# Re-staggering the transposes and input projections beside the recurrent scan, on the tensor engine's feed and the vector engine's drain order

A Trainium2 kernel in raw Bass, reviewed for correctness before it was run.

## The reference

~~~python
import numpy as np
import jax
import jax.numpy as jnp
def _softmax(x, axis=-1):
    return jax.nn.softmax(x, axis=axis)
def _gelu(x):
    return jax.nn.gelu(x, approximate=True)
def _silu(x):
    return jax.nn.silu(x)
def _sigmoid(x):
    return jax.nn.sigmoid(x)
def _layernorm(x, axis=-1, eps=1e-05):
    m = jnp.mean(x, axis=axis, keepdims=True)
    v = jnp.var(x, axis=axis, keepdims=True)
    return (x - m) / jnp.sqrt(v + eps)
def _scatter_add(tgt, idx, src, axis=0):
    return tgt.at[idx].add(src)
def _segment_sum(src, seg, n):
    return jax.ops.segment_sum(src, seg, n)
kernel_name = 'mk_seq_postln_d1_jaxref_r4_c9e7ab'
def setup_inputs(seed: int=0):
    np.random.seed(seed)
    _w = jnp.asarray
    def _L0_attn_setup():
        import jax, jax.numpy as jnp
        import numpy as np
        B, T, D_MODEL, D_STATE = (8, 512, 256, 64)
        key = jax.random.key(seed)
        ks = jax.random.split(key, 11)
        def lecun(k, shape):
            fan_in = shape[0]
            return jax.random.normal(k, shape, jnp.float32) / jnp.sqrt(jnp.float32(fan_in))
        return {'x': jax.random.normal(ks[0], (B, T, D_MODEL), jnp.float32), 'W_in': lecun(ks[1], (D_MODEL, D_STATE)), 'b_in': jnp.zeros((D_STATE,), jnp.float32), 'W_gate': lecun(ks[2], (D_MODEL, D_MODEL)), 'b_gate': jnp.zeros((D_MODEL,), jnp.float32), 'A': lecun(ks[3], (D_STATE, D_STATE)), 'Bm': lecun(ks[4], (D_STATE, D_STATE)), 'C': lecun(ks[5], (D_MODEL, D_STATE)), 'D': lecun(ks[6], (D_MODEL, D_STATE)), 'W_out': lecun(ks[7], (D_MODEL, D_MODEL)), 'b_out': jnp.zeros((D_MODEL,), jnp.float32)}
    _L0_attn_in = _L0_attn_setup()
    def _L0_ffn_setup():
        import jax, jax.numpy as jnp
        import numpy as np
        def _binarize(w):
            alpha = jax.lax.stop_gradient(jnp.mean(jnp.abs(w), axis=1, keepdims=True))
            bw = alpha * jnp.sign(w)
            return w + jax.lax.stop_gradient(bw - w)
        key = jax.random.key(seed)
        k1, k2, k3, k4, k5 = jax.random.split(key, 5)
        D, H = (256, 1024)
        x = jax.random.normal(k1, (64, 196, D), dtype=jnp.float32)
        w1 = jax.random.normal(k2, (H, D), dtype=jnp.float32) * 0.02
        b1 = jax.random.normal(k3, (H,), dtype=jnp.float32) * 0.02
        w2 = jax.random.normal(k4, (D, H), dtype=jnp.float32) * 0.02
        b2 = jax.random.normal(k5, (D,), dtype=jnp.float32) * 0.02
        return {'x': x, 'w1': w1, 'b1': b1, 'w2': w2, 'b2': b2}
    _L0_ffn_in = _L0_ffn_setup()
    _d = {'L0_attn_x': _L0_attn_in['x'], 'L0_attn_W_in': _L0_attn_in['W_in'], 'L0_attn_b_in': _L0_attn_in['b_in'], 'L0_attn_W_gate': _L0_attn_in['W_gate'], 'L0_attn_b_gate': _L0_attn_in['b_gate'], 'L0_attn_A': _L0_attn_in['A'], 'L0_attn_Bm': _L0_attn_in['Bm'], 'L0_attn_C': _L0_attn_in['C'], 'L0_attn_D': _L0_attn_in['D'], 'L0_attn_W_out': _L0_attn_in['W_out'], 'L0_attn_b_out': _L0_attn_in['b_out'], 'L0_ffn_w1': _L0_ffn_in['w1'], 'L0_ffn_b1': _L0_ffn_in['b1'], 'L0_ffn_w2': _L0_ffn_in['w2'], 'L0_ffn_b2': _L0_ffn_in['b2']}
    _x0 = _d['L0_attn_x']
    _d['L0_attn_x'] = jax.random.normal(jax.random.fold_in(jax.random.key(seed), 1), (2, 4096, 256), dtype=_x0.dtype)
    del _x0
    return _d
def reference(L0_attn_x, L0_attn_W_in, L0_attn_b_in, L0_attn_W_gate, L0_attn_b_gate, L0_attn_A, L0_attn_Bm, L0_attn_C, L0_attn_D, L0_attn_W_out, L0_attn_b_out, L0_ffn_w1, L0_ffn_b1, L0_ffn_w2, L0_ffn_b2):
    def _L0_attn_ref(x, W_in, b_in, W_gate, b_gate, A, Bm, C, D, W_out, b_out):
        import jax, jax.numpy as jnp
        import numpy as np
        B, T, D_MODEL, D_STATE = (8, 512, 256, 64)
        b, t, d_model = x.shape
        d_state = A.shape[0]
        u = x @ W_in + b_in
        g = jax.nn.sigmoid(x @ W_gate + b_gate)
        u_seq = jnp.swapaxes(u, 0, 1)
        g_seq = jnp.swapaxes(g, 0, 1)
        x_seq = jnp.swapaxes(x, 0, 1)
        def step(h_prev, inputs):
            u_t, g_t, x_t = inputs
            h_t = jnp.tanh(h_prev @ A + u_t @ Bm)
            y_t = h_t @ C.T + u_t @ D.T
            y_t = g_t * y_t + (1.0 - g_t) * x_t
            return (h_t, y_t)
        h0 = jnp.zeros((b, d_state), x.dtype)
        _, ys = jax.lax.scan(step, h0, xs=(u_seq, g_seq, x_seq))
        ys = jnp.swapaxes(ys, 0, 1)
        return ys @ W_out + b_out + x
    def _L0_ffn_ref(x, w1, b1, w2, b2):
        import jax, jax.numpy as jnp
        import numpy as np
        def _binarize(w):
            alpha = jax.lax.stop_gradient(jnp.mean(jnp.abs(w), axis=1, keepdims=True))
            bw = alpha * jnp.sign(w)
            return w + jax.lax.stop_gradient(bw - w)
        bw1 = _binarize(w1)
        h = jnp.einsum('bsd,hd->bsh', x, bw1) + b1
        h = jax.nn.gelu(h, approximate=False)
        bw2 = _binarize(w2)
        out = jnp.einsum('bsh,dh->bsd', h, bw2) + b2
        return out
    x = L0_attn_x
    x = _layernorm(x + _L0_attn_ref(x, L0_attn_W_in, L0_attn_b_in, L0_attn_W_gate, L0_attn_b_gate, L0_attn_A, L0_attn_Bm, L0_attn_C, L0_attn_D, L0_attn_W_out, L0_attn_b_out), axis=-1)
    x = _layernorm(x + _L0_ffn_ref(x, L0_ffn_w1, L0_ffn_b1, L0_ffn_w2, L0_ffn_b2), axis=-1)
    return x
_drawn_inputs = setup_inputs
def setup_inputs(seed=0):
    import zlib
    import numpy as np
    out = dict(_drawn_inputs(seed))
    spreads = {'L0_attn_b_in': (0.0, 0.52), 'L0_attn_b_gate': (0.0, 0.727), 'L0_attn_b_out': (0.0, 0.1)}
    factors = {'L0_ffn_b1': 8.0, 'L0_ffn_b2': 2.923}
    for name, (base, spread) in spreads.items():
        noise = np.random.default_rng([zlib.crc32(name.encode()), seed]).standard_normal(out[name].shape)
        drawn = base * np.exp(spread * noise) if base else spread * noise
        out[name] = jnp.asarray(drawn.astype(out[name].dtype))
    for name, factor in factors.items():
        out[name] = (out[name] * factor).astype(out[name].dtype)
    return out
~~~

## The kernel before

This version passed the check below.

Parts that the change does not touch are left out, as marked.

~~~python
from contextlib import ExitStack
import concourse.bass as bass
from concourse import mybir
F32 = mybir.dt.float32
F16 = mybir.dt.float16
F32R = mybir.dt.float32r
I32 = mybir.dt.int32
ALU = mybir.AluOpType
ACT = mybir.ActivationFunctionType
AX = mybir.AxisListType
P = 128
STEPS = 4
RING = 3
WARM = 40
LN_EPS = 1e-5
GUESS_TOLERANCE = 2.0 ** -18
X_SCALE = 1024.0
TOP = 2.0 ** 14
EXPONENT_BITS = 0x7F800000
def gated_rnn_ffn(nc, x, W_in, b_in, W_gate, b_gate, A, Bm, C, D, W_out, b_out, w1, b1, w2, b2, out):
    BATCH, T, DM = x.shape
    NS = A.shape[0]
    H = w1.shape[0]
    KD = DM // P
    HC = H // P
    CHUNKS = P // BATCH
    L = T // CHUNKS
    NB = L // STEPS
    N = STEPS * P
    T0 = L - WARM
    B0 = T0 // STEPS
    LATE = 5
    GATED = NB - LATE
    PREP = 10
    assert NS == 64 and KD == 2 and L % STEPS == 0 and T0 % STEPS == 0 and N == 512 and HC == 8
    assert (NB - 1 - B0) % RING == 0 and GATED == NB - B0 + 1
    x_rows = x.rearrange("b (c s) d -> (b c) s d", s=L)
    out_rows = out.rearrange("b (c s) d -> (b c) s d", s=L)
    with ExitStack() as ctx:
        def sb(name, shape, dt=F32):
            return ctx.enter_context(nc.sbuf_tensor(name, shape, dt))
        def sem(name):
            return ctx.enter_context(nc.semaphore(name))
# ... lines 44 to 67 left out
        with nc.sbuf_tensor("neg_w1", [P, HC, DM], F16) as neg_w1, nc.sbuf_tensor("x_load", [P, STEPS, DM], F32) as x_load:
# ... lines 69 to 78 left out
        bank = [ctx.enter_context(nc.psum_tensor(f"bank{i}", [P, N], F32)) for i in range(8)]
# ... lines 80 to 85 left out
        s_x0 = [sem(f"first_step_in{i}") for i in range(STEPS)]
        s_xin = [sem(f"x_block_in{i}") for i in range(RING)]
        s_const = sem("constants_ready")
        s_ident = sem("identity_steps")
# ... lines 90 to 148 left out
        s_st = sem("out_stored")
        def xrow_buf(slot):
            return gT[:, slot].rearrange("p k n -> p (k n)").rearrange("p (s d) -> p s d", d=DM)
        def rows_of(buf, n):
            return buf[:, n].rearrange("p k n -> p (k n)").rearrange("p (s d) -> p s d", d=DM)
        x1T = xT[:, :, :, :].rearrange("p b k n -> p b (k n)").bitcast(F16).rearrange(
            "p b (h s k r) -> p b h s k r", h=2, s=STEPS, k=KD)
        STAGED = 4
# ... lines 157 to 181 left out
        def _(sp):
            for s in range(STEPS):
                sp.dma_start(xrow_buf(0)[:, s, :], x_rows[:, T0 + s, :]).then_inc(s_x0[s], 16)
            for o in range(1, RING):
                sp.dma_start(xrow_buf(o), x_rows[:, T0 + o * STEPS:T0 + (o + 1) * STEPS, :]).then_inc(s_xin[o], 16)
            with sp.Fori(0, (NB - 1 - B0) // RING - 1) as i:
                for q in range(RING):
                    sp.wait_ge(s_xt, i * (RING * STEPS) + (q + 1) * STEPS)
                    sp.dma_start(xrow_buf(q), x_rows[:, bass.ds(i * (RING * STEPS) + (T0 + (RING + q) * STEPS), STEPS), :]
                                 ).then_inc(s_xin[q], 16)
            for o in range(NB - B0 - 1, NB):
                block_o = (B0 + o) % NB
                sp.wait_ge(s_xt, (o - RING + 1) * STEPS)
                sp.dma_start(xrow_buf(o % RING), x_rows[:, block_o * STEPS:(block_o + 1) * STEPS, :]
                             ).then_inc(s_xin[o % RING], 16)
            sp.dma_start(w1_stage, w1.rearrange("(p j) d -> p j d", j=HC)).then_inc(s_w12, 16)
            sp.dma_start(w2_stage, w2.rearrange("(k p) h -> p k h", p=P)).then_inc(s_w12, 16)
# ... lines 199 to 216 left out
        def _(pool):
# ... lines 218 to 244 left out
            def add_bias(n):
                apart(pool)
                pool.wait_ge(s_xl, n * 16 + 16)
                pool.tensor_tensor(x1_rows[:, :, :], x_load[:, :, :],
                                   half_b_out[:, None, :].broadcast_to([P, STEPS, DM]), ALU.add).then_inc(s_xb, 1)
            def residual(n):
                apart(pool)
                pool.wait_ge(s_x1, n * 2 + 2)
                pool.tensor_tensor(rows_of(gT, n), x1_rows[:, :, :],
                                   b2_row[:, None, :].broadcast_to([P, STEPS, DM]), ALU.add).then_inc(s_x1b, 1)
            def second_sum(n):
                apart(pool)
# ... lines 257 to 268 left out
            def iteration(n, stage_y, stage_a, final, align_next=True):
                if stage_y:
                    mix(n + 2)
                if final:
                    second_sum(n - 1)
                if stage_y and align_next:
                    align(n + 3, range(STEPS - 1))
                if stage_a:
                    first_rstd(n + 1, 0)
                if stage_y and align_next:
                    align(n + 3, (STEPS - 1,))
                if stage_a:
# ... lines 281 to 299 left out
            add_bias(1)
            iteration(0, True, True, False)
            with pool.Fori(1, NB - 3) as i:
                iteration(i, True, True, True)
            iteration(NB - 3, True, True, True, align_next=False)
            iteration(NB - 2, False, True, True)
            iteration(NB - 1, False, False, True)
            pool.wait_ge(s_fin, NB * 2 - 1)
            pool.wait_ge(s_x1b, NB)
# ... lines 309 to 315 left out
        def _(act):
# ... lines 317 to 325 left out
            with act.Fori(B0, NB) as j:
                for s in range(STEPS):
                    act.wait_ge(s_scan, j * STEPS + (s + 1 - T0))
                    nc.scalar.activation(hu[0:NS, bass.ds(j * STEPS + s + 1, 1), :],
                                         bank[6 + s % 2][0:NS, None, 0:P], ACT.Tanh).then_inc(s_h, 1)
            def gate(j, m):
                act.wait_ge(s_gmm, j * KD + m + 1)
                nc.scalar.activation(gT[:, j, m, :], bank[m][:, :], ACT.Sigmoid,
                                     bias=b_gate_col[:, m:m + 1]).then_inc(s_g, 1)
            def sweep1_block(j, second, first):
                for s in range(STEPS):
                    act.wait_ge(s_scan, j * STEPS + (WARM + s + 1))
                    nc.scalar.activation(hu[0:NS, bass.ds(j * STEPS + s + 1, 1), :],
                                         bank[6 + s % 2][0:NS, None, 0:P], ACT.Tanh).then_inc(s_h, 1)
                    if s == 0 and second is not None:
                        gate(second, 1)
                    if s == 2 and first is not None:
                        gate(first, 0)
            act.wait_ge(s_wb, 32)
            with act.Fori(0, B0 - 1) as j:
                sweep1_block(j, None, None)
            sweep1_block(B0 - 1, None, 0)
            with act.Fori(B0, NB) as j:
                sweep1_block(j, j - B0, j - (B0 - 1))
# ... lines 350 to 356 left out
            with act.If(differ):
                with act.Fori(0, CHUNKS) as r:
                    with act.Fori(0, L // 2) as j:
                        for s in range(2):
                            act.wait_ge(s_rscan, r * L + j * 2 + s + 1)
                            nc.scalar.activation(hu[0:NS, bass.ds(j * 2 + s + 1, 1), :],
                                                 bank[6 + s][0:NS, None, 0:P], ACT.Tanh).then_inc(s_rh, 1)
            def ys_high(n, m, first=False):
                act.wait_ge(s_ys, n * KD + m + 1)
                if m == 0 and not first:
                    act.wait_ge(s_omm, n * 2)
                nc.scalar.activation(ys_hi[:, m, :], gT[:, n, m, :], ACT.Copy).then_inc(s_yhi, 1)
            def x1_hi(n, pair):
                act.wait_ge(s_x1t, n * 2 + pair + 1)
                nc.scalar.activation(
                    x1T[:, n, 0, 2 * pair:2 * pair + 2].rearrange("p s k r -> p (s k r)"),
                    bank[6 + pair][:, :], ACT.Copy, scale=X_SCALE).then_inc(s_xhi, 1)
            def iteration(n, stage_y, stage_a, first=False):
                for c in range(HC):
                    act.wait_ge(s_f1, n * HC + c + 1)
                    if not (first and c < 2):
                        act.wait_ge(s_hlo, n * HC + c - 1)
                    nc.scalar.activation(g32[:, c % 2, :], bank[4 + c % 2][:, :], ACT.Gelu, bias=b1_col[:, c:c + 1],
                                         scale=alpha1[:, c:c + 1]).then_inc(s_gelu, 1)
                    act.wait_ge(s_gelu, n * HC + c + 1)
                    if not (first and c < 3):
                        act.wait_ge(s_f2, n * HC + c - 2 if c >= 3 else n * HC + (-1, 0, 0)[c])
                    nc.scalar.activation(hid[:, c % 3, 0, :], g32[:, c % 2, :], ACT.Copy,
                                         scale=hid_scale[:, 0:1]).then_inc(s_hhi, 1)
                    if stage_y and c == 2:
                        for m in range(KD):
                            ys_high(n + 2, m)
                    if stage_a and c in (5, 6):
                        x1_hi(n + 1, c - 5)
            for n in range(GATED + 2, NB):
                for m in range(KD):
                    gate(n, m)
                if n == GATED + 2:
                    for m in range(KD):
                        ys_high(0, m, first=True)
            for pair in range(2):
                x1_hi(0, pair)
            nc.scalar.activation(small[0:1, 29:30], ident[0:1, 0:1], ACT.Gelu)
            for m in range(KD):
                ys_high(1, m)
            act.wait_ge(s_scale, 1)
            iteration(0, True, True, first=True)
            with act.Fori(1, NB - 2) as i:
                iteration(i, True, True)
            iteration(NB - 2, False, True)
            iteration(NB - 1, False, False)
        @block.tensor
        def _(pe):
            def transpose_step(o, s, slot, wait_bank=True):
                if wait_bank:
                    pe.wait_ge(s_xtr, o * STEPS - STEPS + s + 1)
                for k in range(KD):
                    done = nc.tensor.transpose(bank[s][:, k * P:(k + 1) * P],
                                               xrow_buf(slot)[:, s, k * P:(k + 1) * P], ident[:, :])
                done.then_inc(s_xt, 1)
            def u_part(o, j, half, k, wait_bank=True):
                if k == 0:
                    pe.wait_ge(s_xtr, o * STEPS + 2 * half + 2)
                    if wait_bank:
                        pe.wait_ge(s_u, o * 2 - 2 + half + 1)
                done = nc.tensor.matmul(bank[4 + half][:, 0:N // 2], w_in[:, k, :],
                                        xT[:, j, k, half * (N // 2):(half + 1) * (N // 2)],
                                        start=(k == 0), stop=(k == KD - 1))
                if k == KD - 1:
                    done.then_inc(s_umm, 1)
            def scan_step(t, parity, done_sem):
                nc.tensor.matmul(bank[6 + parity][0:NS, 0:P], w_rec[:, :], hu[:, t, :],
                                 start=True, stop=True).then_inc(done_sem, 1)
            def arrived(o):
                return 16 * (o // RING + (1 if o % RING else 0))
            def feed(s, o, j, slot, slot2, loads2):
                if s == 0:
                    for tile in range(1, STEPS):
                        transpose_step(o, tile, slot)
                if s == 1:
                    u_part(o, j, 0, 0)
                if s == 2:
                    u_part(o, j, 0, 1)
                    u_part(o, j, 1, 0)
                if s == 3:
                    u_part(o, j, 1, 1)
                    if slot2 is not None:
                        pe.wait_ge(s_xin[slot2], loads2)
                        transpose_step(o + 1, 0, slot2)
            def keep_warm(products):
                for i in range(products):
                    nc.tensor.matmul(bank[7][:, 0:P], hu[0:NS, 0, :], hu[0:NS, 0, :], start=True, stop=True)
            pe.wait_ge(s_h0, 1)
            keep_warm(6)
            pe.wait_ge(s_const, 2)
            for half in range(2):
                for s in (2 * half, 2 * half + 1):
                    pe.wait_ge(s_x0[s], 16)
                    transpose_step(0, s, 0, wait_bank=False)
                    keep_warm(1)
                keep_warm(1)
                if half == 0:
                    pe.wait_ge(s_win, 16)
                    pe.wait_ge(s_h0, 2)
                for k in range(KD):
                    u_part(0, B0, half, k, wait_bank=False)
            pe.wait_ge(s_xin[1], arrived(1))
            transpose_step(1, 0, 1)
            pe.wait_ge(s_wrec, 32)
            def sweep0_block(o, q, nxt, loads2):
                j = o + B0
                for s in range(STEPS):
                    pe.wait_ge(s_u, o * 2 + s // 2 + 1)
                    pe.wait_ge(s_h, o * STEPS + s + 1)
                    scan_step(j * STEPS + s, s % 2, s_scan)
                    feed(s, o + 1, nxt, (q + 1) % RING, (q + 2) % RING, loads2)
            with pe.Fori(0, (NB - 1 - B0) // RING) as i:
                for q in range(RING):
                    sweep0_block(i * RING + q, q, i * RING + (q + 1 + B0), i * 16 + arrived(q + 2))
            sweep0_block(NB - 1 - B0, (NB - 1 - B0) % RING, 0, arrived(NB - 1 - B0 + 2))
            def gate_product(j, m, k, first=False):
                if k == 0 and not first:
                    pe.wait_ge(s_g, j * KD - KD + m + 1)
                done = nc.tensor.matmul(bank[m][:, :], w_gate[:, k, m * P:(m + 1) * P], xT[:, j, k, :],
                                        start=(k == 0), stop=(k == KD - 1))
                if k == KD - 1:
                    done.then_inc(s_gmm, 1)
            def gate_block(j):
                for m in range(KD):
                    for k in range(KD):
                        gate_product(j, m, k)
            pe.wait_ge(s_guess, 1)
            def sweep1_step(j, s):
                pe.wait_ge(s_h, j * STEPS + (1 + WARM + s))
                scan_step(j * STEPS + s, s % 2, s_scan)
            for j in range(B0 - 1):
                o = NB - B0 + 1 + j
                for s in range(STEPS):
                    pe.wait_ge(s_u, (o - 1) * 2 + s // 2 + 1)
                    sweep1_step(j, s)
                    feed(s, o, j + 1, o % RING, (o + 1) % RING if o + 1 < NB else None, arrived(o + 1))
            pe.wait_ge(s_wb, 32)
            for s in range(STEPS):
                pe.wait_ge(s_u, (NB - 1) * 2 + s // 2 + 1)
                sweep1_step(B0 - 1, s)
                gate_product(0, s // 2, s % 2, first=True)
            def gated_block(j, beside=None):
                for s in range(STEPS):
                    sweep1_step(j, s)
                    gate_product(j - (B0 - 1), s // 2, s % 2)
                    if beside is not None:
                        beside(s)
            def prepare_signs(s):
                if s == 0:
                    pe.wait_ge(s_sgn, 2)
                    for k in range(KD):
                        for j in range(HC):
                            done = nc.tensor.transpose(bank[2 + k][:, :].bitcast(F16)[:, j * P:(j + 1) * P],
                                                       w1_sgn[:, j, k * P:(k + 1) * P], ident16[:, :])
                        done.then_inc(s_wtp, 1)
                if s == 1:
                    for j in range(HC):
                        for k in range(KD):
                            at = (j % 4) * DM + k * P
                            done = nc.tensor.transpose(bank[4 + j // 4][:, :].bitcast(F16)[:, at:at + P],
                                                       w2_sgn[:, k, :].rearrange("p (q j) -> p q j", j=HC)[:, :, j],
                                                       ident16[:, :])
                        if j % 4 == 3:
                            done.then_inc(s_wtp, 1)
            def prepare_rows(s):
                if s == 0:
                    pe.wait_ge(s_wc, 96)
                    pe.wait_ge(s_wt, 1)
                    for k in range(KD):
                        done = nc.tensor.transpose(bank[2][:, k * P:(k + 1) * P], cd_stage[:, k, :], ident[:, :])
                    done.then_inc(s_cdp, 1)
                    pe.wait_ge(s_dg, 2)
                    pe.wait_ge(s_wt, 2)
                    for k in range(KD):
                        done = nc.tensor.matmul(bank[3][:, k * P:(k + 1) * P], ones, diag[:, k, :], start=True, stop=True)
                    done.then_inc(s_a2p, 1)
                    pe.wait_ge(s_prep, 4)
                    pe.wait_ge(s_wt, 3)
                    nc.tensor.transpose(bank[4][0:1, 0:P], bound_max, ident[:, :]).then_inc(s_mt, 1)
                if s == 2:
                    pe.wait_ge(s_m1, 1)
                    pe.wait_ge(s_wt, 4)
                    nc.tensor.matmul(bank[5][:, 0:1], ones[0:1, :], bound_all, start=True,
                                     stop=True).then_inc(s_mb, 1)
            with pe.Fori(B0, PREP) as j:
                gated_block(j)
            gated_block(PREP, prepare_signs)
            gated_block(PREP + 1, prepare_rows)
            with pe.Fori(PREP + 2, NB) as j:
                gated_block(j)
            gate_block(GATED)
            pe.wait_ge(s_cmp, 3)
            nc.tensor.matmul(bank[6][0:1, 0:1], gap_flag, ones[0:NS, 0:1], start=True, stop=True).then_inc(s_cnt, 1)
            gate_block(GATED + 1)
            pe.wait_ge(s_flag, 1)
            differ = pe.value_load(flag_i[0:1, 0:1], min_val=0, max_val=NS)
            with pe.If(differ):
                with pe.Fori(0, CHUNKS) as r:
                    with pe.Fori(0, L // 2) as j:
                        for s in range(2):
                            pe.wait_ge(s_rh, r * (L + 1) + j * 2 + s + 1)
                            scan_step(j * 2 + s, s, s_rscan)
            def y_products(n, first=False):
                pe.wait_ge(s_shift, n * STEPS + STEPS)
                for m in range(KD):
                    if not first:
                        pe.wait_ge(s_t, n * KD - KD + m + 1)
                    nc.tensor.matmul(bank[2 + m][:, :], cd_t[:, m * P:(m + 1) * P],
                                     hu[:, bass.ds(n * STEPS, STEPS), :].rearrange("p s r -> p (s r)"),
                                     start=True, stop=True).then_inc(s_ymm, 1)
            def out_products(n, pair, first=False):
                pe.wait_ge(s_ylo, n * KD + KD)
                if not first:
                    pe.wait_ge(s_xlo, n * 2 - 1 + pair)
                for e in range(2):
                    tile = 2 * pair + e
                    rows = slice(tile * P, (tile + 1) * P)
                    parts = [(ys, w, k) for k in range(KD)
                             for ys, w in ((ys_hi[:, k, rows], w_out_hi), (ys_hi[:, k, rows], w_out_lo),
# ... lines 581 to 585 left out
            def x1_transposes(n, pair):
                pe.wait_ge(s_x1, n * 2 + pair + 1)
                for e in range(2):
                    for k in range(KD):
                        at = (e * KD + k) * P
                        done = nc.tensor.transpose(bank[6 + pair][:, at:at + P],
                                                   x1_rows[:, 2 * pair + e, k * P:(k + 1) * P], ident[:, :])
                done.then_inc(s_x1t, 1)
            def hidden(n, c, first=False):
                if c == 0:
                    pe.wait_ge(s_xlo, n * 2 + 2)
                if not (first and c < 2):
                    pe.wait_ge(s_gelu, n * HC + c - 1)
                for k in range(KD):
                    for part in range(2):
                        done = nc.tensor.matmul(bank[4 + c % 2][:, :], w1s[:, k, c * P:(c + 1) * P],
                                                x1T[:, n, part, :, k, :],
                                                start=(k == 0 and part == 0), stop=(k == KD - 1 and part == 1))
                done.then_inc(s_f1, 1)
            def ffn_out(n, c, first=False):
                pe.wait_ge(s_hlo, n * HC + c + 1)
                for tile in range(STEPS):
                    if c == 0 and not first and tile % 2 == 0:
                        pe.wait_ge(s_fin, n * 2 - 1 + tile // 2)
                    for part in range(2):
                        done = nc.tensor.matmul(bank[tile // 2][:, tile % 2 * DM:(tile % 2 + 1) * DM],
                                                hid[:, c % 3, part, tile * P:(tile + 1) * P],
                                                w2s[:, c, :], start=(c == 0 and part == 0 and tile % 2 == 0),
                                                stop=(c == HC - 1 and part == 1 and tile % 2 == 1))
                done.then_inc(s_f2, 1)
            def iteration(n, stage_y, stage_a, first=False):
                for c in range(HC):
                    hidden(n, c, first)
                    if c == 0:
                        if stage_y and not first:
                            y_products(n + 2)
                        if not first:
                            ffn_out(n - 1, HC - 1)
                    if stage_a and c in (1, 2):
                        out_products(n + 1, c - 1)
                    if c >= 2:
                        ffn_out(n, c - 2, first)
                    if stage_a and c in (5, 6):
                        x1_transposes(n + 1, c - 5)
                ffn_out(n, HC - 2)
            pe.wait_ge(s_wsplit, 2)
            y_products(0, first=True)
            gate_block(GATED + 2)
            gate_block(GATED + 3)
            for pair in range(2):
                out_products(0, pair, first=True)
            y_products(1)
            gate_block(GATED + 4)
            for pair in range(2):
                x1_transposes(0, pair)
            y_products(2)
            pe.wait_ge(s_wt, 4)
            pe.wait_ge(s_scale, 1)
            iteration(0, True, True, first=True)
            with pe.Fori(1, NB - 2) as i:
                iteration(i, True, True)
            iteration(NB - 2, False, True)
            iteration(NB - 1, False, False)
            ffn_out(NB - 1, HC - 1)
        @block.vector
        def _(dve):
            def x_out(o, j, s):
                dve.wait_ge(s_xt, o * STEPS + s + 1)
                nc.vector.tensor_copy(xT[:, j, :, s * P:(s + 1) * P],
                                      bank[s][:, 0:DM].rearrange("p (k r) -> p k r", k=KD)).then_inc(s_xtr, 1)
            def u_out(o, j, half):
                dve.wait_ge(s_umm, o * 2 + half + 1)
                nc.vector.tensor_scalar(
                    hu[NS:P, bass.ds(j * STEPS + half * 2, 2), :],
                    bank[4 + half][NS:P, 0:N // 2].rearrange("p (s r) -> p s r", r=P),
                    b_in_col[NS:P, :], None, ALU.add).then_inc(s_u, 1)
            x_out(0, B0, 0)
            x_out(0, B0, 1)
            dve.wait_ge(s_bin, 16)
            u_out(0, B0, 0)
            x_out(0, B0, 2)
            x_out(0, B0, 3)
            u_out(0, B0, 1)
            def take(o, j):
                for s in range(STEPS):
                    x_out(o, j, s)
                for half in range(2):
                    u_out(o, j, half)
            with dve.Fori(0, (NB - 1 - B0) // RING) as i:
                for q in range(1, RING + 1):
                    take(i * RING + q, i * RING + (B0 + q))
            take(NB - B0, 0)
            dve.wait_ge(s_h, 1 + WARM)
            nc.vector.tensor_copy(guess, end_state).then_inc(s_guess, 1)
            for j in range(1, B0):
                take(NB - B0 + j, j)
            dve.wait_ge(s_w12, 32)
            nc.vector.tensor_scalar(neg_w1[:, :, :], w1_stage, 0.0, None, ALU.is_lt)
            nc.vector.tensor_scalar(neg_w2, w2_stage, 0.0, None, ALU.is_lt)
            nc.vector.tensor_reduce(alpha1[:, :], w1_stage, AX.X, ALU.add, apply_absolute_value=True)
            nc.vector.tensor_reduce(alpha2[:, :], w2_stage, AX.X, ALU.add, apply_absolute_value=True).then_inc(s_prep, 1)
            dve.wait_ge(s_prep, 1)
            nc.vector.scalar_tensor_tensor(out=w1_sgn, in0=w1_stage, scalar=0.0, in1=neg_w1[:, :, :], op0=ALU.is_gt,
                                           op1=ALU.subtract).then_inc(s_sgn, 1)
            nc.vector.scalar_tensor_tensor(out=w2_sgn, in0=w2_stage, scalar=0.0, in1=neg_w2, op0=ALU.is_gt,
                                           op1=ALU.subtract).then_inc(s_sgn, 1)
            dve.wait_ge(s_wc, 96)
            nc.vector.tensor_copy(w_out_hi[:, :, :], w_out_stage).then_inc(s_wsplit, 1)
            dve.wait_ge(s_wsplit, 1)
            nc.vector.tensor_tensor(w_out_lo[:, :, :], w_out_stage, w_out_hi[:, :, :].bitcast(F32),
                                    ALU.subtract).then_inc(s_wsplit, 1)
            dve.wait_ge(s_wsplit, 2)
            nc.vector.memset(ones, 1.0)
            dve.wait_ge(s_const, 3)
            for k in range(KD):
                nc.vector.tensor_scalar(diag[:, k, :], ident[:, :], alpha2[:, k:k + 1], 1.0 / H, ALU.mult,
                                        ALU.mult).then_inc(s_dg, 1)
            nc.vector.scalar_tensor_tensor(out=abs_b1, in0=b1_col[:, :], scalar=-1.0, in1=b1_col[:, :], op0=ALU.mult,
                                           op1=ALU.max).then_inc(s_prep, 1)
            dve.wait_ge(s_prep, 2)
            nc.vector.tensor_tensor(bound, alpha1[:, :], abs_b1, ALU.add).then_inc(s_prep, 1)
            dve.wait_ge(s_prep, 3)
            nc.vector.tensor_reduce(bound_max, bound, AX.X, ALU.max).then_inc(s_prep, 1)
            nc.vector.tensor_scalar(alpha1[:, :], alpha1[:, :], 1.0 / (DM * X_SCALE), None, ALU.mult).then_inc(s_prep, 1)
            def keep_x(j):
                dve.wait_ge(s_g, j * KD + KD)
                nc.vector.scalar_tensor_tensor(
                    out=xT[:, j].rearrange("p k n -> p (k n)"), in0=gT[:, j].rearrange("p k n -> p (k n)"),
                    scalar=-1.0, in1=xT[:, j].rearrange("p k n -> p (k n)"), op0=ALU.add,
                    op1=ALU.mult).then_inc(s_gx, 1)
            with dve.Fori(0, PREP - B0) as j:
                keep_x(j)
            for w in range(4):
                dve.wait_ge(s_wtp, w + 1)
                src = bank[2 + w][:, :].bitcast(F16)
                if w < 2:
                    nc.vector.tensor_copy(w1s[:, w, :], src).then_inc(s_wt, 1)
                else:
                    nc.vector.tensor_copy(w2s[:, (w - 2) * 4:(w - 1) * 4, :].rearrange("p j d -> p (j d)"),
                                          src).then_inc(s_wt, 1)
            nc.vector.tensor_scalar(half_b_out[:, :], half_b_out[:, :], 0.5, None, ALU.mult).then_inc(s_hb, 1)
            dve.wait_ge(s_cdp, 1)
            nc.vector.tensor_copy(cd_t[:, :], bank[2][:, 0:DM]).then_inc(s_cd, 1)
            dve.wait_ge(s_mt, 1)
            nc.vector.tensor_reduce(bound_all, bank[4][0:1, 0:P], AX.X, ALU.max).then_inc(s_m1, 1)
            dve.wait_ge(s_mb, 1)
            nc.vector.tensor_scalar(bound_pow, bank[5][:, 0:1], 2.0 ** -100, None, ALU.max).then_inc(s_prep, 1)
            dve.wait_ge(s_prep, 6)
            nc.vector.tensor_single_scalar(bound_pow.bitcast(I32), bound_pow.bitcast(I32), EXPONENT_BITS,
                                           ALU.bitwise_and).then_inc(s_prep, 1)
            dve.wait_ge(s_prep, 7)
            nc.vector.tensor_scalar(inv_scale, bound_pow, 1.0 / TOP, None, ALU.mult).then_inc(s_prep, 1)
            dve.wait_ge(s_prep, 8)
            nc.vector.reciprocal(hid_scale, inv_scale).then_inc(s_prep, 1)
            dve.wait_ge(s_a2p, 1)
            nc.vector.tensor_scalar(alpha2_row[:, :], bank[3][:, 0:DM], inv_scale, None, ALU.mult).then_inc(s_a2, 1)
            with dve.Fori(PREP - B0, GATED - 1) as j:
                keep_x(j)
            dve.wait_ge(s_h, 1 + WARM + L)
            nc.vector.tensor_tensor(gap, end_state, guess, ALU.subtract).then_inc(s_cmp, 1)
            dve.wait_ge(s_cmp, 1)
            nc.vector.tensor_reduce(gap_max, gap, AX.XY, ALU.max, apply_absolute_value=True).then_inc(s_cmp, 1)
            dve.wait_ge(s_cmp, 2)
            nc.vector.tensor_scalar(gap_flag, gap_max, GUESS_TOLERANCE, None, ALU.is_gt).then_inc(s_cmp, 1)
            dve.wait_ge(s_cnt, 1)
            nc.vector.tensor_copy(flag_i[:, :], bank[6][0:1, 0:1]).then_inc(s_flag, 1)
            dve.wait_ge(s_flag, 1)
            differ = dve.value_load(flag_i[0:1, 0:1], min_val=0, max_val=NS)
            with dve.If(differ):
                nc.vector.tensor_copy(guess, end_state).then_inc(s_rh, 1)
                with dve.Fori(1, CHUNKS) as r:
# ... lines 757 to 769 left out
            PER = 9
# ... lines 771 to 787 left out
            def add_eps(which, tiles, done_sem):
                lo, hi = tiles[0], tiles[-1] + 1
                nc.vector.tensor_scalar(rstd[:, which, lo:hi], moments[:, which, lo:hi, 1], LN_EPS, None,
                                        ALU.add).then_inc(done_sem, 1)
            def normalise(which, rows, tiles, done_sem):
# ... lines 793 to 796 left out
            PAIRS = ((0, 1), (2, 3))
            ALL = (0, 1, 2, 3)
# ... lines 799 to 816 left out
            def pair_sums(pair):
                return nc.vector.tensor_tensor(fin[:, 2 * pair:2 * pair + 2, :],
                                               bank[pair][:, :].rearrange("p (e d) -> p e d", d=DM),
                                               alpha2_row[:, None, :].broadcast_to([P, 2, DM]), ALU.mult)
            def ffn_scale(n):
                dve.wait_ge(s_f2, n * HC + HC)
                for pair in range(2):
                    pair_sums(pair).then_inc(s_fin, 1)
            def iteration(n, stage_y, stage_a, final, store, base, kept=()):
                link = base
                rows2 = rows_of(gT, n - 1) if final else None
                if store:
                    second_norm(n - 2)
# ... lines 830 to 899 left out
                hidden_lo(n, 7)
                return link
            def align(n):
                for step in range(n * STEPS, (n + 1) * STEPS):
# ... lines 904 to 932 left out
            dve.wait_ge(s_x1, 2)
            nc.vector.tensor_tensor(rows_of(gT, 0), x1_rows[:, :, :], b2_row[:, None, :].broadcast_to([P, STEPS, DM]),
                                    ALU.add).then_inc(s_x1b, 1)
            for pair in range(2):
                x1_lo(0, pair)
            at = iteration(0, True, True, False, False, link, kept=(GATED + 2, GATED + 3))
            at = iteration(1, True, True, True, False, at, kept=(GATED + 4,))
            with dve.Fori(2, NB - 2) as i:
                iteration(i, True, True, True, True, i * PER + (at - 2 * PER))
            at = iteration(NB - 2, False, True, True, True, at + (NB - 4) * PER)
            at = iteration(NB - 1, False, False, True, True, at)
            second_norm(NB - 2)
            link = at
# ... lines 946 to 966 left out
_INS = ['L0_attn_x', 'L0_attn_W_in', 'L0_attn_b_in', 'L0_attn_W_gate', 'L0_attn_b_gate', 'L0_attn_A', 'L0_attn_Bm',
        'L0_attn_C', 'L0_attn_D', 'L0_attn_W_out', 'L0_attn_b_out', 'L0_ffn_w1', 'L0_ffn_b1', 'L0_ffn_w2', 'L0_ffn_b2']
def kernel(**inputs):
# ... lines 970 to 972 left out
    from concourse.bass_utils import run_bass_kernel_spmd as _run
    nc = _bacc.Bacc("TRN2", target_bir_lowering=False, num_devices=1)
    arrays, args = {}, []
    for name in _INS:
        a = _np.ascontiguousarray(inputs[name])
        arrays[f"in_{name}"] = a
        args.append(nc.dram_tensor(f"in_{name}", a.shape, _mybir.dt.from_np(a.dtype), kind="ExternalInput").ap())
    shape = arrays["in_L0_attn_x"].shape
    args.append(nc.dram_tensor("out_rows", shape, _mybir.dt.float32, kind="ExternalOutput").ap())
    gated_rnn_ffn(nc, *args)
    r = _run(nc, [arrays], core_ids=[0])
    return r.results[0]["out_rows"]
~~~

## The change

The tensor engine interleaves each scan step with work that prepares later blocks. The new `feed` spreads that work more evenly: the two tail transposes of the next block go at steps 0 and 1, the two head transposes of the block after it at steps 2 and 3, and the last product of the current block's input projection moves to step 0 of its own block. The vector engine's drains are regrouped into `heads` and `rest` so that they follow the same order, with the second half of each `u` block evacuated after the next block's first two transposes. The most loaded scan step should then have less PE work beside it.

~~~diff
--- before.py
+++ after.py
@@ -428,22 +428,26 @@
                 nc.tensor.matmul(bank[6 + parity][0:NS, 0:P], w_rec[:, :], hu[:, t, :],
                                  start=True, stop=True).then_inc(done_sem, 1)
             def arrived(o):
                 return 16 * (o // RING + (1 if o % RING else 0))
-            def feed(s, o, j, slot, slot2, loads2):
+            def feed(s, o, j, nxt=None, slot=None, slot2=None, loads2=0):
                 if s == 0:
-                    for tile in range(1, STEPS):
-                        transpose_step(o, tile, slot)
+                    u_part(o, j, 1, 1)
+                    if nxt is not None:
+                        transpose_step(o + 1, 2, slot)
+                if nxt is None:
+                    return
                 if s == 1:
-                    u_part(o, j, 0, 0)
+                    transpose_step(o + 1, 3, slot)
+                    u_part(o + 1, nxt, 0, 0)
                 if s == 2:
-                    u_part(o, j, 0, 1)
-                    u_part(o, j, 1, 0)
+                    u_part(o + 1, nxt, 0, 1)
                 if s == 3:
-                    u_part(o, j, 1, 1)
-                    if slot2 is not None:
+                    u_part(o + 1, nxt, 1, 0)
+                if s >= 2 and slot2 is not None:
+                    if s == 2:
                         pe.wait_ge(s_xin[slot2], loads2)
-                        transpose_step(o + 1, 0, slot2)
+                    transpose_step(o + 2, s - 2, slot2)
             def keep_warm(products):
                 for i in range(products):
                     nc.tensor.matmul(bank[7][:, 0:P], hu[0:NS, 0, :], hu[0:NS, 0, :], start=True, stop=True)
             pe.wait_ge(s_h0, 1)
@@ -458,19 +462,21 @@
                 if half == 0:
                     pe.wait_ge(s_win, 16)
                     pe.wait_ge(s_h0, 2)
                 for k in range(KD):
-                    u_part(0, B0, half, k, wait_bank=False)
+                    if half == 0 or k == 0:
+                        u_part(0, B0, half, k, wait_bank=False)
             pe.wait_ge(s_xin[1], arrived(1))
-            transpose_step(1, 0, 1)
+            for s in range(2):
+                transpose_step(1, s, 1)
             pe.wait_ge(s_wrec, 32)
             def sweep0_block(o, q, nxt, loads2):
                 j = o + B0
                 for s in range(STEPS):
                     pe.wait_ge(s_u, o * 2 + s // 2 + 1)
                     pe.wait_ge(s_h, o * STEPS + s + 1)
                     scan_step(j * STEPS + s, s % 2, s_scan)
-                    feed(s, o + 1, nxt, (q + 1) % RING, (q + 2) % RING, loads2)
+                    feed(s, o, j, nxt, (q + 1) % RING, (q + 2) % RING, loads2)
             with pe.Fori(0, (NB - 1 - B0) // RING) as i:
                 for q in range(RING):
                     sweep0_block(i * RING + q, q, i * RING + (q + 1 + B0), i * 16 + arrived(q + 2))
             sweep0_block(NB - 1 - B0, (NB - 1 - B0) % RING, 0, arrived(NB - 1 - B0 + 2))
@@ -493,13 +499,14 @@
                 o = NB - B0 + 1 + j
                 for s in range(STEPS):
                     pe.wait_ge(s_u, (o - 1) * 2 + s // 2 + 1)
                     sweep1_step(j, s)
-                    feed(s, o, j + 1, o % RING, (o + 1) % RING if o + 1 < NB else None, arrived(o + 1))
+                    feed(s, o - 1, j, j + 1, o % RING, (o + 1) % RING if o + 1 < NB else None, arrived(o + 1))
             pe.wait_ge(s_wb, 32)
             for s in range(STEPS):
                 pe.wait_ge(s_u, (NB - 1) * 2 + s // 2 + 1)
                 sweep1_step(B0 - 1, s)
+                feed(s, NB - 1, B0 - 1)
                 gate_product(0, s // 2, s % 2, first=True)
             def gated_block(j, beside=None):
                 for s in range(STEPS):
                     sweep1_step(j, s)
@@ -658,28 +665,35 @@
                 nc.vector.tensor_scalar(
                     hu[NS:P, bass.ds(j * STEPS + half * 2, 2), :],
                     bank[4 + half][NS:P, 0:N // 2].rearrange("p (s r) -> p s r", r=P),
                     b_in_col[NS:P, :], None, ALU.add).then_inc(s_u, 1)
-            x_out(0, B0, 0)
-            x_out(0, B0, 1)
+            def heads(o, j):
+                for s in range(2):
+                    x_out(o, j, s)
+            def rest(o, j, before):
+                u_out(o - 1, before, 1)
+                for s in range(2, STEPS):
+                    x_out(o, j, s)
+                u_out(o, j, 0)
+            heads(0, B0)
             dve.wait_ge(s_bin, 16)
             u_out(0, B0, 0)
-            x_out(0, B0, 2)
-            x_out(0, B0, 3)
-            u_out(0, B0, 1)
-            def take(o, j):
-                for s in range(STEPS):
-                    x_out(o, j, s)
-                for half in range(2):
-                    u_out(o, j, half)
+            for s in range(2, STEPS):
+                x_out(0, B0, s)
             with dve.Fori(0, (NB - 1 - B0) // RING) as i:
                 for q in range(1, RING + 1):
-                    take(i * RING + q, i * RING + (B0 + q))
-            take(NB - B0, 0)
+                    heads(i * RING + q, i * RING + (B0 + q))
+                    rest(i * RING + q, i * RING + (B0 + q), i * RING + (B0 + q - 1))
+            heads(NB - B0, 0)
+            rest(NB - B0, 0, NB - 1)
+            heads(NB - B0 + 1, 1)
             dve.wait_ge(s_h, 1 + WARM)
             nc.vector.tensor_copy(guess, end_state).then_inc(s_guess, 1)
             for j in range(1, B0):
-                take(NB - B0 + j, j)
+                rest(NB - B0 + j, j, j - 1)
+                if j + 1 < B0:
+                    heads(NB - B0 + j + 1, j + 1)
+            u_out(NB - 1, B0 - 1, 1)
             dve.wait_ge(s_w12, 32)
             nc.vector.tensor_scalar(neg_w1[:, :, :], w1_stage, 0.0, None, ALU.is_lt)
             nc.vector.tensor_scalar(neg_w2, w2_stage, 0.0, None, ALU.is_lt)
             nc.vector.tensor_reduce(alpha1[:, :], w1_stage, AX.X, ALU.add, apply_absolute_value=True)
~~~

## The check

The check is the build for the chip, then a run in the instruction-level simulator with its race detector on. The run must end, and the outputs must be finite and agree with the reference within bounds. The ways it can end:

A. it passes
B. a data race: two accesses to the same memory (SBUF, PSUM or DRAM) that nothing orders, a PSUM bank conflict among them
C. a semaphore race: a wait that different increments can meet, or an increment or clear that is not ordered with a wait and can change what the wait sees
D. deadlock or hang: instructions wait on each other for ever, whether the build finds the cycle, the simulator stops, or the run times out
E. NaN or inf turns up in an output or on the way
F. wrong values: finite, but they differ from the reference by more than the check allows
G. a read of memory that was never written or still holds another tile's data, or an access out of bounds
H. the build refuses the kernel: no space, an operand or instruction that the hardware rules do not allow, or a check of the builder such as low-precision accumulation
I. the chip stops the program with an error

## The review, before the run

Constants: L=64, NB=16, B0=6, T0=24, RING=3. Feed index o runs 0..15 over blocks 6..15, then 0..5.

**Order of counted signals.** `s_xt`, `s_xtr`, `s_umm` and `s_u` are waited on by position, so each must still rise in (o, s) or (o, half) order.
- PE transposes: (0,0..3), (1,0), (1,1), then per block o: (o+1,2), (o+1,3), (o+2,0), (o+2,1). This is strictly sequential.
- PE projections finish (0,0), (0,1) at step 0 of block 0, then (1,0), (1,1) and so on.
- DVE runs x(o,0), x(o,1), u(o-1,1), x(o,2), x(o,3), u(o,0). Both `s_xtr` and `s_u` stay sequential.
- Totals are 64 and 32. The final `u_out(NB - 1, B0 - 1, 1)` supplies the 32nd `s_u`.

**Deadlock, general block o.**
- Step 0 needs `s_u` 2o+1, which is u(o,0). It was ready after block o-1.
- Step 1: `u_part(o + 1, nxt, 0, 0)` needs `s_xtr` 4o+6, which are the heads of o+1, transposed in block o-1.
- Step 2 needs u(o,1). Its product `u_part(o, j, 1, 1)` was issued at step 0, and DVE reaches it right after those heads.
- Step 3: `u_part(o + 1, nxt, 1, 0)` needs `s_xtr` 4o+8. Transposes (o+1,2) and (o+1,3) were issued at steps 0 and 1.

No cycle appears.

**Around the guess.** DVE runs `heads(NB - B0 + 1, 1)` before `dve.wait_ge(s_h, 1 + WARM)`. T(11,0) and T(11,1) are issued at steps 2 and 3 of block 9, before PE waits on `s_guess`. Everything PE needs in block 9 (u(9,1), x(10,1), x(10,3)) precedes that DVE wait. u(10,1) comes after the guess, and its product comes at step 0 of sweep-1 block 0, after `s_guess`. Consistent.

**End of the feed.** At j=4, `slot2` is None, T(15,2) and T(15,3) finish, and `u_part(15,5,1,0)` waits for `s_xtr` 64. At j=5, `feed(s, NB - 1, B0 - 1)` issues only the closing product, before the step-2 wait for `s_u` 32. The call with `nxt` equal to 0 is safe because the test is `is None`.

**PSUM banks.**
- Banks 0–3: each transpose waits for the previous block's drain of the same bank.
- Bank 4: the next start waits for `s_u` 2o+1.
- Bank 5: the group now stays open across a block edge and the loop's back edge. The intervening PE writes go to bank 6 (scan), bank 1 (transpose) and, in the prologue, banks 0, 1 and 6. Nothing clears bank 5's written bits; the Trainium skill's PSUM page limits a start flag's clearing to its own bank. The next start there waits for `s_u` 2o+2, so DVE is not still reading.
- `gate_product(0, ..., first=True)` writes banks 0 and 1 with no wait of its own. The `s_xtr` 64 wait at j=4 proves both were drained. Banks 4 and 5 are reused only after `s_u` 32.

**Row ring.** T(o+2,0) and T(o+2,1) read slot (o+2)%3 after `pe.wait_ge(s_xin[slot2], loads2)`. `i * 16 + arrived(q + 2)` equals arrived(o+2). The load of o+2 waits only for block o-1's last transpose. A refill waits for all four transposes of the old tenant, so no slot is overwritten while read. Slot 0 receives o=3,6,9,12,15, which is five loads, and arrived(15)=80. T(1,1) follows the existing `s_xin[1]` wait. ACT's `gate(0, 0)` overwrites ring slot 0 only after the j=4 transposes.

**SBUF.** Each `xT` block and each `u` row pair of `hu` is written once before its readers. The postponed u(10,1) writes partitions 64–127, while tanh outputs use 0–63.

**Indices and numerics.** `before` is B0+o-1, the block of o-1; after the loop it is 15, then j-1. Largest loop block is 15. Accumulation order within each product is unchanged.

Least trust goes to the bank 5 group held open over the back edge, and to omitted lines that might use these counters as proxies. The first is already the style of `ffn_out(n - 1, HC - 1)`; the counters' meaning is unchanged.

A 93%, B 2%, C 1%, D 2%, E 0.3%, F 0.7%, G 0.3%, H 0.5%, I 0.2%.
Forecast: A

## The result

The version passed the check.

## An earlier try

An earlier version of this change deadlocked:

~~~text
DeadlockException: Deadlock detected!
simulate(): machine quiescent with 17 timeline(s) still parked — deadlock:
  core 0 I-108: parked on SemWait { wait: SyncWait { sync_type: semaphore, id: 116, ant_name: Some("x_transposed"), wait_mode: sem_ge_imm, wait_value: Some(48), wait_reg: None }, receive_overhead_ns: 0 }
  core 0 I-1505: parked on SemWait { wait: SyncWait { sync_type: semaphore, id: 122, ant_name: Some("guess_set"), wait_mode: sem_ge_imm, wait_value: Some(1), wait_reg: None }, receive_overhead_ns: 12 }
  core 0 I-190: parked on SemWait { wait: SyncWait { sync_type: semaphore, id: 131, ant_name: Some("states_final"), wait_mode: sem_ge_imm, wait_value: Some(1), wait_reg: None }, receive_overhead_ns: 8 }
  core 0 I-2986: parked on SemWait { wait: SyncWait { sync_type: semaphore, id: 116, ant_name: Some("x_transposed"), wait_mode: sem_ge_imm, wait_value: Some(46), wait_reg: None }, receive_overhead_ns: 7 }
  core 0 I-2988: parked on DeviceAcquire { device: Engine { engine: DVE, component: WAIT_STAGE }, role: OTHER, parts: DeviceParts { mask: 65535, mode: 0 } }
[cut]
~~~

From that version to this one:

~~~diff
--- before.py
+++ after.py
@@ -460,19 +460,20 @@
                     keep_warm(1)
                 keep_warm(1)
                 if half == 0:
                     pe.wait_ge(s_win, 16)
                     pe.wait_ge(s_h0, 2)
                 for k in range(KD):
                     if half == 0 or k == 0:
                         u_part(0, B0, half, k, wait_bank=False)
             pe.wait_ge(s_xin[1], arrived(1))
-            transpose_step(1, 0, 1)
+            for s in range(2):
+                transpose_step(1, s, 1)
             pe.wait_ge(s_wrec, 32)
             def sweep0_block(o, q, nxt, loads2):
                 j = o + B0
                 for s in range(STEPS):
                     pe.wait_ge(s_u, o * 2 + s // 2 + 1)
                     pe.wait_ge(s_h, o * STEPS + s + 1)
                     scan_step(j * STEPS + s, s % 2, s_scan)
                     feed(s, o, j, nxt, (q + 1) % RING, (q + 2) % RING, loads2)
             with pe.Fori(0, (NB - 1 - B0) // RING) as i:
~~~

## Why

The change holds because PE still issues every counted transpose and projection in the order in which DVE counts them, with none missing. The earlier try shows what one missing transpose does.

**The seed of the transpose pipeline.** In the passing version PE transposes tiles (0,0) to (0,3), then `for s in range(2): transpose_step(1, s, 1)`. Each `feed` for block o then adds (o+1,2), (o+1,3), (o+2,0) and (o+2,1). The sum is 4 + 2 + 40 for o = 0 to 9, + 16 for sweep-1 j = 0 to 3, + 2 at j = 4. That makes 64, which is 16 blocks of 4 tiles.

The earlier try kept `transpose_step(1, 0, 1)`, so tile (1,1) was never transposed. `x_out` waits on `o * STEPS + s + 1`, a bare count, so (1,2) satisfied the wait meant for (1,1). Every later count ran one behind its tile.

**Why that try stopped where it did.** Before `pe.wait_ge(s_guess, 1)` PE had issued 4 + 1 + 40 = 45 transposes. In code order, DVE reaches `heads(NB - B0 + 1, 1)` before the copy that ends in `.then_inc(s_guess, 1)`. The second `x_out` there is o = 11, s = 1, and waits for 46. PE's 46th transpose comes in sweep 1, after its wait on `s_guess`. So DVE waited for a transpose from PE, and PE waited for DVE's increment.

The dump agrees: "x_transposed" at 46 and "guess_set" at 1. The wait for 48 fits SP at o = 14, from `(o - RING + 1) * STEPS`. It is downstream of the cycle.

In the passing version the count at that point is 4 + 2 + 40 = 46, exactly enough. The DVE order there is unchanged between the two versions, so the one seed line decides.

**What the deadlock hid.** In the earlier try `x_out(1, B0 + 1, 1)`, which came before the stop, must have copied bank 1 while it still held tile (0,1). Without the stop at the guess, the wait `s_xtr` 64 at j = 4 would have stalled as well, because only 63 transposes exist. The dump shows neither, and the second was not reached; both follow from the counts.

**The bank 5 group left open.** `u_part(o + 1, nxt, 1, 0)` opens it at step 3 and `u_part(o, j, 1, 1)` closes it at step 0 of the next block, sometimes over the loop's back edge. Between the two, PE writes only other banks, and the Trainium skill's PSUM page confines the clearing by a start flag to the output's own bank. The opening waits for `s_u` 2o+2, so DVE has drained the previous u half. Omitting the last block's `feed(s, NB - 1, B0 - 1)` would leave u(15,1) without its product and the step-2 wait for `s_u` 32 unmet (not run).

**The u drains.** DVE runs u(o-1,1), x(o,2), x(o,3), u(o,0) after `heads`, and PE finishes the u halves in the same order. `u_out(NB - 1, B0 - 1, 1)` gives the 32nd increment.

**Row ring.** `loads2` equals `arrived(o + 2)`, and a refill waits for all four transposes of the slot's old block.

**Not settled.** The line that names `s_xt` is left out, and the dump does not name the engine of the instructions parked on semaphores; both are inferred from the wait values. The wait on "states_final" cannot be placed from the lines shown. No run shows whether the new spacing is faster.

## On a chip

The pass leaves open whether the bank 5 sum, now held open across scan matmuls and a loop back edge, accumulates on silicon as it did in the simulator; the skill's PSUM page supports it, since clearing is confined to the output's own bank, and no chip run is shown. Any gain in PE time beside the scan steps is also open, and nothing shown measures it.

## The review in hindsight

The review was right, and two steps decided it. One was writing out PE's transposes as "(0,0..3), (1,0), (1,1), then per block o: (o+1,2), (o+1,3), (o+2,0), (o+2,1)" and calling them strictly sequential. The other was the guess paragraph: "T(11,0) and T(11,1) are issued at steps 2 and 3 of block 9, before PE waits on `s_guess`". Those are the counts that the earlier try got wrong by one.

The weak point is the ranking. The review gave least trust to bank 5 and the omitted lines, while a place with no slack was the seed: 46 transposes issued against a wait for 46. It listed (1,1) in the transpose order and checked its load wait, but did not state that margin. It also stated "Totals are 64 and 32" without printing the sum, 4 + 2 + 40 + 16 + 2, which a reader would need to see that a seed of one tile falls short.

## What to carry to other kernels

When a software pipeline is shifted, count the prologue's share together with every trip and the tail, and compare the sum with the consumer's last wait. The earlier try was one transpose short in its prologue and stopped ten blocks later, in a cycle with `s_guess`. Where a consumer waits on a bare count, also check that the order of items matches: a missing item lets the next one satisfy its wait. At each point where two engines hand control to each other, such as the guess here, compute how many increments the producer has issued before it blocks and how many the consumer needs first.
